# The gated feed-forward product on VectorE planned as two separate work items, for both the routed/shared steps and the dense last sequence

A Trainium2 kernel in raw Bass, reviewed for correctness before it was run.

## The reference

~~~python
import numpy as np
import jax
import jax.numpy as jnp
def _softmax(x, axis=-1):
    return jax.nn.softmax(x, axis=axis)
def _gelu(x):
    return jax.nn.gelu(x, approximate=True)
def _silu(x):
    return jax.nn.silu(x)
def _sigmoid(x):
    return jax.nn.sigmoid(x)
def _layernorm(x, axis=-1, eps=1e-05):
    m = jnp.mean(x, axis=axis, keepdims=True)
    v = jnp.var(x, axis=axis, keepdims=True)
    return (x - m) / jnp.sqrt(v + eps)
def _scatter_add(tgt, idx, src, axis=0):
    return tgt.at[idx].add(src)
def _segment_sum(src, seg, n):
    return jax.ops.segment_sum(src, seg, n)
kernel_name = 'mk_seq_postln_d1_jaxref_r8_7b682f'
def setup_inputs(seed: int=0):
    np.random.seed(seed)
    _w = jnp.asarray
    def _L0_attn_setup():
        import jax, jax.numpy as jnp
        import numpy as np
        D_MODEL = 128
        NUM_HEADS = 16
        D_K = D_MODEL // NUM_HEADS
        ROPE_THETA = 10000.0
        def _apply_rope(t):
            S, dk = (t.shape[-2], t.shape[-1])
            inv_freq = 1.0 / ROPE_THETA ** (jnp.arange(0, dk, 2) / dk)
            angles = jnp.outer(jnp.arange(S), inv_freq)
            cos = jnp.repeat(jnp.cos(angles), 2, axis=-1).astype(t.dtype)
            sin = jnp.repeat(jnp.sin(angles), 2, axis=-1).astype(t.dtype)
            t_even = t[..., 0::2]
            t_odd = t[..., 1::2]
            t_rot = jnp.stack([-t_odd, t_even], axis=-1).reshape(t.shape)
            return t * cos + t_rot * sin
        key = jax.random.key(seed)
        kx, kq, kk, kv, ko = jax.random.split(key, 5)
        B, S = (4, 256)
        std = (2.0 / (D_MODEL + D_MODEL)) ** 0.5
        def w(k):
            return jax.random.truncated_normal(k, -3.0, 3.0, (D_MODEL, D_MODEL), jnp.float32) * std
        return {'x': jax.random.normal(kx, (B, S, D_MODEL), jnp.float32), 'Wq': w(kq), 'Wk': w(kk), 'Wv': w(kv), 'Wo': w(ko)}
    _L0_attn_in = _L0_attn_setup()
    def _L0_ffn_setup():
        import jax, jax.numpy as jnp
        import numpy as np
        D, H, E, K, S = (128, 256, 8, 2, 1)
        B, L = (4, 256)
        key = jax.random.key(seed)
        ks = jax.random.split(key, 9)
        std = 0.02
        return {'x': jax.random.normal(ks[0], (B, L, D), dtype=jnp.float32), 'router_w': jax.random.normal(ks[1], (E, D), dtype=jnp.float32) * std, 'experts_bias': jnp.zeros((E,), dtype=jnp.float32), 'w1': jax.random.normal(ks[2], (E, D, H), dtype=jnp.float32) * std, 'w3': jax.random.normal(ks[3], (E, D, H), dtype=jnp.float32) * std, 'w2': jax.random.normal(ks[4], (E, H, D), dtype=jnp.float32) * std, 'sw1': jax.random.normal(ks[5], (S, D, H), dtype=jnp.float32) * std, 'sw3': jax.random.normal(ks[6], (S, D, H), dtype=jnp.float32) * std, 'sw2': jax.random.normal(ks[7], (S, H, D), dtype=jnp.float32) * std}
    _L0_ffn_in = _L0_ffn_setup()
    _d = {'L0_attn_x': _L0_attn_in['x'], 'L0_attn_Wq': _L0_attn_in['Wq'], 'L0_attn_Wk': _L0_attn_in['Wk'], 'L0_attn_Wv': _L0_attn_in['Wv'], 'L0_attn_Wo': _L0_attn_in['Wo'], 'L0_ffn_router_w': _L0_ffn_in['router_w'], 'L0_ffn_experts_bias': _L0_ffn_in['experts_bias'], 'L0_ffn_w1': _L0_ffn_in['w1'], 'L0_ffn_w3': _L0_ffn_in['w3'], 'L0_ffn_w2': _L0_ffn_in['w2'], 'L0_ffn_sw1': _L0_ffn_in['sw1'], 'L0_ffn_sw3': _L0_ffn_in['sw3'], 'L0_ffn_sw2': _L0_ffn_in['sw2']}
    _x0 = _d['L0_attn_x']
    _d['L0_attn_x'] = jax.random.normal(jax.random.fold_in(jax.random.key(seed), 1), (8, 512, 128), dtype=_x0.dtype)
    del _x0
    return _d
def reference(L0_attn_x, L0_attn_Wq, L0_attn_Wk, L0_attn_Wv, L0_attn_Wo, L0_ffn_router_w, L0_ffn_experts_bias, L0_ffn_w1, L0_ffn_w3, L0_ffn_w2, L0_ffn_sw1, L0_ffn_sw3, L0_ffn_sw2):
    def _L0_attn_ref(x, Wq, Wk, Wv, Wo):
        import jax, jax.numpy as jnp
        import numpy as np
        D_MODEL = 128
        NUM_HEADS = 16
        D_K = D_MODEL // NUM_HEADS
        ROPE_THETA = 10000.0
        def _apply_rope(t):
            S, dk = (t.shape[-2], t.shape[-1])
            inv_freq = 1.0 / ROPE_THETA ** (jnp.arange(0, dk, 2) / dk)
            angles = jnp.outer(jnp.arange(S), inv_freq)
            cos = jnp.repeat(jnp.cos(angles), 2, axis=-1).astype(t.dtype)
            sin = jnp.repeat(jnp.sin(angles), 2, axis=-1).astype(t.dtype)
            t_even = t[..., 0::2]
            t_odd = t[..., 1::2]
            t_rot = jnp.stack([-t_odd, t_even], axis=-1).reshape(t.shape)
            return t * cos + t_rot * sin
        B, S, D = x.shape
        H, dk = (NUM_HEADS, D_K)
        q = jnp.einsum('bsi,io->bso', x, Wq).reshape(B, S, H, dk).swapaxes(1, 2)
        k = jnp.einsum('bsi,io->bso', x, Wk).reshape(B, S, H, dk).swapaxes(1, 2)
        v = jnp.einsum('bsi,io->bso', x, Wv).reshape(B, S, H, dk).swapaxes(1, 2)
        q = _apply_rope(q)
        k = _apply_rope(k)
        scores = jnp.einsum('bhqd,bhkd->bhqk', q, k) / dk ** 0.5
        causal = jnp.tril(jnp.ones((S, S), dtype=bool))
        scores = jnp.where(causal, scores, -jnp.inf)
        attn = jax.nn.softmax(scores, axis=-1)
        out = jnp.einsum('bhqk,bhkd->bhqd', attn, v)
        out = out.swapaxes(1, 2).reshape(B, S, D)
        return jnp.einsum('bsi,io->bso', out, Wo)
    def _L0_ffn_ref(x, router_w, experts_bias, w1, w3, w2, sw1, sw3, sw2):
        import jax, jax.numpy as jnp
        import numpy as np
        D, H, E, K, S = (128, 256, 8, 2, 1)
        B, L = (4, 256)
        b, l, d = x.shape
        xf = x.reshape(-1, d)
        sg = jnp.einsum('td,sdh->tsh', xf, sw1)
        su = jnp.einsum('td,sdh->tsh', xf, sw3)
        shared_out = jnp.einsum('tsh,shd->td', jax.nn.silu(sg) * su, sw2)
        logits = xf @ router_w.T + experts_bias
        rw, sel = jax.lax.top_k(logits, K)
        rw = jax.nn.softmax(rw.astype(jnp.float32), axis=-1).astype(x.dtype)
        cw = (jax.nn.one_hot(sel, E, dtype=x.dtype) * rw[..., None]).sum(axis=1)
        g = jnp.einsum('td,edh->teh', xf, w1)
        u = jnp.einsum('td,edh->teh', xf, w3)
        eo = jax.nn.silu(g) * u
        moe_out = jnp.einsum('te,teh,ehd->td', cw, eo, w2)
        return (moe_out + shared_out).reshape(b, l, d)
    x = L0_attn_x
    x = _layernorm(x + _L0_attn_ref(x, L0_attn_Wq, L0_attn_Wk, L0_attn_Wv, L0_attn_Wo), axis=-1)
    x = _layernorm(x + _L0_ffn_ref(x, L0_ffn_router_w, L0_ffn_experts_bias, L0_ffn_w1, L0_ffn_w3, L0_ffn_w2, L0_ffn_sw1, L0_ffn_sw3, L0_ffn_sw2), axis=-1)
    return x
_drawn_inputs = setup_inputs
def setup_inputs(seed=0):
    import zlib
    import numpy as np
    out = dict(_drawn_inputs(seed))
    spreads = {'L0_ffn_experts_bias': (0.0, 0.8)}
    factors = {'L0_ffn_router_w': 8.0,
     'L0_ffn_w1': 8.0,
     'L0_ffn_w3': 8.0,
     'L0_ffn_w2': 8.0,
     'L0_ffn_sw1': 6.965,
     'L0_ffn_sw3': 6.879,
     'L0_ffn_sw2': 6.885}
    for name, (base, spread) in spreads.items():
        noise = np.random.default_rng([zlib.crc32(name.encode()), seed]).standard_normal(out[name].shape)
        drawn = base * np.exp(spread * noise) if base else spread * noise
        out[name] = jnp.asarray(drawn.astype(out[name].dtype))
    for name, factor in factors.items():
        out[name] = (out[name] * factor).astype(out[name].dtype)
    return out
~~~

## The kernel before

This version passed the check below.

Parts that the change does not touch are left out, as marked.

~~~python
from contextlib import ExitStack
import numpy as np
import concourse.bass as bass
from concourse import mybir
ALU = mybir.AluOpType
ACT = mybir.ActivationFunctionType
F32 = mybir.dt.float32
BF16 = mybir.dt.bfloat16
I32 = mybir.dt.int32
U32 = mybir.dt.uint32
AX_X = mybir.AxisListType.X
P = 128
NEG = -3.0e38
EPS = 1e-5
TWO_ONES = float(np.array([0x3F803F80], np.uint32).view(np.float32)[0])
SLOTS = [(0, 0), (0, 1), (1, 0), (1, 1), (0, 2), (2, 0), (3, 3)]
FIRST = [(6, 1), (0, 1), (2, 1), (5, 1), (1, 1), (3, 1), (0, 0), (1, 0), (4, 0), (4, 1), (2, 0), (3, 0), (5, 0)]
BY_ACT = [(0, 3), (0, 5), (0, 7), (0, 8), (0, 11), (0, 12)]
SORTED = [[0], [1, 2], [3, 4], [5, 6]]
AT = dict(weight_ahead=76.6758, tables=4.6839, fill=-92.6537, fill_step=26.5101, routed0=9.7812, routed1=-2.4771,
          routed2=94.1742, stay=0.5066, values=-6.0437, v=28.6479, rows1=-3.4282, maxima1=-70.9427, heads_T0=-13.9465,
          heads_T1=-146.4493, out_T=8.173, out=-103.0336, ln1_stats=-14.654, ln1=4.2788, x1_T=25.3213, router=35.3098,
          weights=73.6842, load_residual=141.5857, load_x=-38.9539, x_T=-67.1932, project0=-52.9724,
          project1=-59.7359, rope=22.9814, rest=116.8036, low=-83.9468, store_parts=-114.2905, stack0=-83.7348,
          stack1=-47.6884, rows0=-4.6968, maxima0=-79.5766, count=-2.5934, rank=-88.8743, scatter=128.3214,
          scatter_step=0.3553, shared=24.003, shared_step=2.5976, routed=49.6062, margin=1.4161, apart=2.141,
          T=-0.828, tanh=18.0034, glu=-7.352, down=-59.9696, stored=-39.2754, weight_late=17.0329, gather=24.049,
          gather_step=0.0, combine=48.0274, lull_from=-59.7088, lull_to=20.1841, lull=1.5999,
          routed_last_but_one=-1.7702, routed_last=8.4694, apart_last=0.0, gather_last=153.9798,
          gather_step_last=1.0755, combine_last=22.0226, dense=30.4663, dense_step=3.1375, dense_tanh=-11.569,
          dense_glu=66.1028, dense_down=60.2332, dense_mix=-44.1709, dense_weight=-101.7562,
          dense_weight_step=16.4612)
PHASES = 12
LATER = {("act", "T"): (-231.19, -197.78, -432.38, -591.81, -659.48, -656.25, -505.22, -392.93, -156.67, -102.89,
         31.91, -192.47),
         ("act", "dense_tanh"): (259.86, 5.55, 88.3, 123.29, -266.78, 26.21, -94.53, -202.83, -202.46, 138.49, 34.8,
         -229.97),
         ("act", "down"): (503.15, 706.19, 606.53, 390.33, 661.04, 699.08, 784.95, 610.94, 583.32, 497.16, 148.96,
         119.18),
         ("act", "first_act"): (-70.69, -58.42, -81.48, -18.87, -2.13, -35.69, 6.35, -32.88, -52.62, -44.48, -30.03,
# ... lines 41 to 175 left out
         217.7)}
COST = dict(
    pe=dict(x_T=(480, 660), project=(1800, 1970), v=(930, 1080), max_rows=(110, 290), values=(2300, 2390), heads_T=(890, 1060),
            out_T=(490, 630), out=(970, 1160), x1_T=(490, 660), router=(880, 1060), count=(220, 310), rank=(620, 720),
            T=(110, 290), gate=(910, 1080), down=(460, 620), dense_gate=(1720, 1880), dense_down=(1800, 1960), dense_end=(460, 620), score_pair=(235, 410), max_pair=(235, 410)),
    act=dict(x_T=(490, 620), rope=(960, 1080), rest=(960, 1080), store_last=(600, 3600), first_act=(600, 2600), v=(490, 620), values=(490, 620), out=(490, 620),
             x1_T=(490, 620), weights=(110, 220), T=(160, 300), tanh=(275, 410), dense_tanh=(490, 620), down=(173, 300), scores=(480, 620)),
    dve=dict(project=(1200, 1310), max=(690, 800), max_rows=(1085, 1180), rope=(1160, 1250), rest=(1160, 1250),
             low=(1160, 1280), heads_T=(803, 910), ln1_stats=(2120, 2260), ln1=(1030, 1140), router=(1955, 2060),
             weights=(490, 600), count=(560, 660), rank=(1480, 1590), glu=(790, 900), dense_glu=(1280, 1400), mix=(1140, 1260), mix_end=(280, 400), combine=(2340, 2340),
             ln2_stats=(1390, 1510), ln2=(1030, 1140)),
    pool=dict(rope=(2310, 2380), rest=(2090, 2160), low=(2090, 2160), scores=(365, 440), scatter=(1010, 4700),
              gather=(1010, 4700), shared_rows=(415, 480), ln1=(1030, 1090), ln2=(1030, 1090)),
    sp=dict(tables=(1800, 4500), fill=(800, 4500), load_x=(500, 2900), load_residual=(500, 3800), store_parts=(700, 3700), stack=(635, 2900), first=(480, 2500), maxima=(1800, 2950),
            load_rows=(480, 4200), weight=(1000, 4300), store_rows=(480, 3400), out_rows=(480, 3300)))
SMALL = dict(max=0.89, rope=0.55, rest=0.55, low=0.55)
QUARTER = {("dve", "ln2_stats"): 0.36, ("dve", "ln2"): 0.28, ("pool", "ln2"): 0.9, ("sp", "out_rows"): 0.9}
FIRST_ISSUES = 6000
GAP, GAP_LAST, GAP_END = 2600, 1300, 0
HOLD = 1000
SWITCH = 180
HELD = dict(score_pair=4, max_pair=4)
READ = dict(ln1_stats=650, router=450, count=300, rank=900)
PLANNED = []
def build_block(nc, x, wq, wk, wqr, wkr, wv, wo, cos, sin, ident, mask, router, bias, experts, consts, out):
    B, S, D = x.shape
    NE = experts.shape[0]
    E = NE - 1
    W = experts.shape[2]
    H = 16
    DK = D // H
    T = S // P
    SCALE = float(DK) ** -0.5
    KS = 64
    FLAT = len(SLOTS) - 1
    PER_PV = 4
    HH = H // 2
    MAX_UNITS = [[(0, 3, 0)], [(1, 3, 0)], [(0, 2, 0), (0, 0, 3 * P)], [(1, 2, 0), (1, 0, 3 * P)],
                 [(0, 1, 0), (1, 1, 2 * P)]]
    PAIR_UNITS = [[(0, 0, 0)], [(1, 0, 0)], [(0, 1, 0), (0, 3, 3 * P)], [(1, 1, 0), (1, 3, 3 * P)],
                  [(0, 2, 0), (1, 2, 2 * P)]]
    NU = len(PAIR_UNITS)
    NB = NU * (H // 2)
    BLOCKS = H // 4
    LEAD = 3
    GROUPS = H // PER_PV
    UPG = NB // GROUPS
    PRING = 16
    group_of = {s: g for g, members in enumerate(SORTED) for s in members}
    TILES = [2 * len(members) * S // P + E - 1 for members in SORTED]
    NT = max(TILES)
    MOST = max(len(members) for members in SORTED) * T
    LAST, DENSE = B - 1, len(SORTED)
    XQ = 4
    PLACES = 3
    XRING, WRING, YRING, HRING, TRING = 3, 8, 4, 3, 3
    X1RING, ACCRING = 6, 8
    FILL = 3
    FILLS = (NT + FILL - 1) // FILL
# ... lines 235 to 321 left out
    over = NB * LAST + NB
    weighed = max(at for at, _, kind, _ in events if kind == "weight") + 0.01
    for e in range(E):
        at = over + AT["dense"] + AT["dense_step"] * 2 * e
        add(max(over + AT["dense_weight"], weighed) + AT["dense_weight_step"] * e, "weight", DENSE, e)
        for c in range(2):
            now = at + AT["dense_step"] * c
            add(now, "dense_gate", e, c)
            add(now + AT["dense_tanh"], "dense_tanh", e, c)
            add(now + AT["dense_glu"], "dense_glu", e, c)
        if e < E - 1:
            add(at + AT["dense_down"], "dense_down", e)
            add(at + AT["dense_down"] + AT["dense_mix"], "mix", e)
        else:
            for t in range(T):
                add(at + AT["dense_down"] + 0.1 * t, "dense_end", t)
                add(at + AT["dense_down"] + AT["dense_mix"] + 0.1 * t, "mix_end", t)
    end = max(at + AT["dense_down"] + AT["dense_mix"], max(at for at, _, kind, _ in events if kind == "out_rows"))
    for k, kind in enumerate(("ln2_stats", "ln2", "out_rows")):
        for t in range(T):
# ... lines 342 to 344 left out
    steps, last_at = [], None
    for at, _, kind, key in sorted(events):
        if kind == "step":
            last_at = at if last_at is None else max(at, last_at + AT["apart"])
            steps.append((last_at, key))
    for i, (at, key) in enumerate(steps):
        if key[0] == "routed":
            add(at + AT["T"], "T", *key[1:])
        add(at, "gate", i)
        for kind in ("tanh", "glu", "down"):
            add(at + AT[kind], kind, i)
        add(at + AT["stored"], "shared_rows" if key[0] == "shared" else stored_by(key[1])[1], i)
    STEP = [key for _, key in steps]
    step_of = {key: i for i, key in enumerate(STEP)}
    READER = {"out_T": ("act", "out"), "out": ("dve", "ln1_stats"), "max_rows": ("dve", "max_rows"), "router": ("dve", "router"),
              "count": ("dve", "count"), "rank": ("dve", "rank"), "gate": ("dve", "glu"), "project": ("dve", "project"),
              "heads_T": ("dve", "heads_T"), "score_pair": ("act", "scores"), "max_pair": ("dve", "max"),
              "dense_gate": ("dve", "dense_glu"), "dense_down": ("dve", "mix"), "dense_end": ("dve", "mix_end")}
    order_of = {}
    for at, _, kind, key in sorted(events, key=lambda event: event[:2]):
# ... lines 365 to 368 left out
    weight_at = {key: n for n, (_, key) in enumerate(order_of["weight"])}
    shared_at = {i: n for n, i in enumerate(i for i, key in enumerate(STEP) if key[0] == "shared")}
    tiles_in = {g: [(s, t, r) for s in members for t in range(T) for r in range(2)] for g, members in enumerate(SORTED)}
    loads_in = {g: (TILES[g] + XQ - 1) // XQ for g in range(len(SORTED))}
    def uses_of(kind, key):
        engine, reader = READER.get(kind, ("act", kind))
        if kind in ("score_pair", "max_pair"):
            units = [(key[0], 2 * key[1] + pair) for pair in range(2)]
            return [((reader, *unit), (engine, reader, *unit)) for unit in units]
        if kind in ("project", "heads_T", "dense_gate"):
            return [((kind, *key, n), (engine, reader, *key)) for n in range(2)]
        return [((kind, *key), (engine, reader, *key))]
    def weight_read_by(g, k):
        if g < DENSE:
            return ("down", step_of[("routed", g, k)])
        return ("dense_down", k) if k < E - 1 else ("dense_end", T - 1)
    def split(kind, s):
        return [("dve" if s == 0 else "pool", kind, s, n) for n in split_of(s)]
    def stacked_by(s, half):
# ... lines 388 to 397 left out
    def needs(engine, kind, *key):
# ... lines 399 to 458 left out
        if engine == "act":
# ... lines 460 to 465 left out
                return first_needs(*key[1:])
            if kind == "store_last":
                _, g, k = STEP[s]
                return [("act", "down", s)] + [("pool", "gather", g - 2, *tile) for tile in tiles_in.get(g - 2, ()) if k == 0]
            if kind == "out":
                return [("pe", "out_T", s, 0)]
            if kind == "weights":
                return [("dve", "router", s, 0)]
            if kind == "tanh":
                return [("pe", "gate", s), ("dve", "glu", s - 2)]
            if kind == "dense_tanh":
                return [("pe", "dense_gate", *key), ("dve", "dense_glu", s - 1, key[1])]
            if kind == "scores":
                n = NB * s + key[1] - PRING
                return [("pe", "score_pair", s, key[1] // 2), ("pe", "values", n // NB, n % NB // UPG)]
            return [("pe", kind, *key)]
        if engine == "dve":
            if kind == "max":
                return [("pe", "max_pair", s, key[1] // 2)]
            if kind == "rope":
                return [("dve", "project", s, key[1])]
# ... lines 487 to 490 left out
            if kind == "ln1":
                found = [("pool", "ln1", s, 0)]
                if s >= X1RING:
                    g = group_of[s - X1RING]
                    found += [("pool", "scatter", g, *tile) for tile in tiles_in[g]]
                    found += [("pool", "shared_rows", step_of[("shared", s - X1RING, t)]) for t in range(T)]
                return found
            if kind == "weights":
                return [("act", "weights", s, 0)]
            if kind == "glu":
                return [("act", "tanh", s), ("pe", "down", s - HRING)]
            if kind == "combine":
                return [("pool", "gather", group_of[s], s, t, r) for t in range(T) for r in range(2)] + \
                       [("pool", "shared_rows", step_of[("shared", s, t)]) for t in range(T)] + [("dve", "weights", s, 0)]
            if kind == "dense_glu":
                return [("act", "dense_tanh", *key), ("pe", "dense_down", s - 2)]
            if kind == "mix":
                return [("pe", "dense_down", s), ("dve", "weights", LAST, 0)] + \
                       [("pool", "shared_rows", step_of[("shared", LAST, t)]) for t in range(T)]
            if kind == "mix_end":
                return [("pe", "dense_end", s), ("dve", "mix", E - 2)]
            if kind == "ln2_stats":
                return [("dve", "mix_end", key[1]) if s == LAST else ("dve", "combine", *key), ("dve", "ln2", s - 1, T)]
            if kind == "ln2":
                return [("pool", "ln2", *key), ("sp", "out_rows", s - 1, T)]
# ... lines 516 to 576 left out
    def plan():
# ... lines 578 to 606 left out
        while tries:
# ... lines 608 to 612 left out
            for kind, found in queue[engine].items():
# ... lines 614 to 617 left out
                if engine == "pe" and tiled == (kind in ("score_pair", "max_pair")):
                    rank -= AT["stay"]
                if waits[part] or due[part] > now or best is not None and first <= rank:
                    continue
                if kind in ("scatter", "gather"):
# ... lines 623 to 693 left out
    with ExitStack() as ctx:
        def sb(name, shape, dt=F32):
            return ctx.enter_context(nc.sbuf_tensor(name, shape, dt))
        def sem(name):
            return ctx.enter_context(nc.semaphore(name))
# ... lines 699 to 739 left out
        scratch = nc.dram_tensor("parts_scratch", [2, 4, P, S], BF16).ap()
        rows_in = [nc.dram_tensor(f"rows_in{n}", [NT * P, D], F32).ap() for n in range(2)]
        rows_out = [nc.dram_tensor(f"rows_out{n}", [NT * P, D], F32).ap() for n in range(2)]
        ps = ctx.enter_context(nc.psum_tensor("ps", [P, 8, S], F32))
# ... lines 744 to 778 left out
        def full(*use):
            return bank_full[bank_of[use]]
        def free(*use):
            return bank_free[bank_of[use]]
        def filled(*use):
# ... lines 784 to 787 left out
        STACK = 16 * len(SLOTS)
        FIRST_LOADS = 4
        WARM = 10
# ... lines 791 to 806 left out
        def rope_sum(eng, s, n):
            for c in (n,) if n < 2 else range(2):
                for turned in range(2):
                    eng.wait_ge(*drained("project", s, c, turned))
            c = halves(n)
            eng.tensor_tensor(qk[:, c, :], qk[:, c, :], rest[:, c, :], ALU.add).then_inc(qk_sb, 1)
# ... lines 813 to 843 left out
        def store_rows(eng, i):
            _, g, k = STEP[i]
            use = routed_use[(g, k)]
            eng.wait_ge(*drained("down", i))
            if k == 0 and g >= 2:
                for s in SORTED[g - 2]:
# ... lines 850 to 948 left out
        def _(pool):
# ... lines 950 to 972 left out
            def scatter(g, s, t, r):
# ... lines 974 to 981 left out
                pool.indirect_dma_start(
                    out=rows_in[g % 2], out_offset=bass.IndirectOffsetOnAxis(ap=slot[:, r, s, t:t + 1], axis=0),
                    in_=x1[:, s % X1RING, t, :], in_offset=None).then_inc(scattered[g % 2], 16)
            def gather(g, s, t, r):
                if s == SORTED[g][0] and t == 0 and r == 0:
                    for n in range(YRING):
# ... lines 988 to 994 left out
            def add_shared(i):
                _, s, t = STEP[i]
                pool.wait_ge(*drained("down", i))
                if t == 0 and s >= ACCRING:
                    pool.wait_ge(y_sb_done, T * (s - ACCRING + 1))
# ... lines 1000 to 1024 left out
        def _(act):
            def exp_unit(s, v):
# ... lines 1027 to 1031 left out
                act.activation(probs[:, (s * NB + v) % PRING, :], bank("scores", s, v), ACT.Exp, scale=SCALE)\
                   .then_inc(free("scores", s, v), 1)
            def copy_xT(s):
                act.wait_ge(*filled("x_T", s, 0))
                if s >= 2:
                    act.wait_ge(*filled("v", s - 2, 0))
                    for c in range(2):
                        act.wait_ge(*filled("project", s - 2, c, 1))
                act.activation(xT[:, s % 2, :], bank("x_T", s, 0), ACT.Copy).then_inc(free("x_T", s, 0), 1)
            def split_high(s, n):
                if s > 0:
# ... lines 1043 to 1053 left out
            def store_v(s):
# ... lines 1055 to 1059 left out
                act.activation(va[:, :, :, 0:DK], bank("v", s, 0).rearrange("p (t h d) -> p t h d", t=T, h=H),
                               ACT.Copy).then_inc(free("v", s, 0), 1)
            def values_out(s, g):
                act.wait_ge(*filled("values", s, g))
                if g == 0 and s > 0:
                    act.wait_ge(*filled("heads_T", s - 1, 1, 1))
                act.activation(ot[:, g, :], bank("values", s, g), ACT.Copy).then_inc(free("values", s, g), 1)
            def copy_onT(s):
                act.wait_ge(*filled("out_T", s, 0))
                act.activation(onT[:, :], bank("out_T", s, 0), ACT.Copy).then_inc(free("out_T", s, 0), 1)
            def copy_x1T(s):
                act.wait_ge(*filled("x1_T", s, 0))
                if s >= 2:
                    for t in range(T):
                        act.wait_ge(*filled("gate", step_of[("shared", s - 2, t)]))
                act.activation(x1T[:, s % 2, :], bank("x1_T", s, 0), ACT.Copy).then_inc(free("x1_T", s, 0), 1)
            def gap_exp(s):
                act.wait_ge(gap_done, s + 1)
                act.activation(egap[:, :], gap[:, :], ACT.Exp).then_inc(egap_done, 1)
            def copy_rows_T(g, k):
                use = routed_use[(g, k)]
                act.wait_ge(*filled("T", g, k))
                if use >= TRING:
                    act.wait_ge(*filled("gate", step_of[("routed", *routed_key[use - TRING])]))
                act.activation(xgT[:, use % TRING, :], bank("T", g, k)[:, 0:P], ACT.Copy).then_inc(free("T", g, k), 1)
            def half_tanh(i):
                act.wait_ge(*filled("gate", i))
                if i >= 2:
                    act.wait_ge(gate_done, i - 1)
                act.activation(th[:, i % 2, :], bank("gate", i)[:, 0:2 * P], ACT.Tanh, scale=0.5).then_inc(th_done, 1)
            def copy_rows(i):
                act.wait_ge(*filled("down", i))
                if STEP[i][0] == "shared":
                    use = shared_use[i]
                    if use >= 2:
                        act.wait_ge(acc_done, use - 1)
                    act.activation(y_shared[:, use % 2, :], bank("down", i)[:, 0:D], ACT.Copy).then_inc(free("down", i), 1)
                else:
                    use = routed_use[STEP[i][1:]]
                    if use >= YRING:
                        act.wait_ge(rows_stored[use % YRING], 16 * (use // YRING))
                    act.activation(y_routed[:, use % YRING, :], bank("down", i)[:, 0:D], ACT.Copy).then_inc(free("down", i), 1)
            def dense_tanh(e, c):
                n = 2 * e + c
                act.wait_ge(*filled("dense_gate", e, c, 1))
                if e > 0:
                    act.wait_ge(*drained("dense_gate", e - 1, c, 0))
                act.activation(dense_th[:, c, :], bank("dense_gate", e, c, 0), ACT.Tanh, scale=0.5).then_inc(dense_th_done, 1)
            act.wait_ge(setup_p, 1)
            act.activation(egap[:, :], minus_half[:, :], ACT.Exp)
# ... lines 1110 to 1141 left out
        def _(pe):
            def take(*use):
                if nth[use] > 0:
                    pe.wait_ge(free(*use), nth[use])
            def x_transposes(s):
                pe.wait_ge(x_in, s * 16 + 16)
# ... lines 1148 to 1150 left out
                last.then_inc(full("x_T", s, 0), 1)
            def project(s, c):
                pe.wait_ge(*drained("x_T", s, 0))
                for n, w in enumerate(((wq_sb, wqr_sb), (wk_sb, wkr_sb))[c]):
                    take("project", s, c, n)
                    pe.matmul(bank("project", s, c, n), w[:, :], xT[:, s % 2, :], start=True, stop=True)\
                      .then_inc(full("project", s, c, n), 1)
            def project_v(s):
                pe.wait_ge(*drained("x_T", s, 0))
# ... lines 1160 to 1208 left out
            def heads_transposes(s, pair):
                pe.wait_ge(*drained("values", s, GROUPS - 1))
                for n in range(2):
                    t = 2 * pair + n
                    take("heads_T", s, pair, n)
                    for g in range(GROUPS):
                        last = pe.transpose(bank("heads_T", s, pair, n)[:, g * P:(g + 1) * P], ot[:, g, t * P:(t + 1) * P], ident_sb[:, :])
                    last.then_inc(full("heads_T", s, pair, n), 1)
            def out_transposes(s):
                for pair in range(2):
                    for n in range(2):
                        pe.wait_ge(*drained("heads_T", s, pair, n))
                take("out_T", s, 0)
                for t in range(T):
# ... lines 1223 to 1244 left out
            def count_experts(g):
# ... lines 1246 to 1249 left out
                for n, (s, t) in enumerate(tiles):
                    last = pe.matmul(bank("count", g)[0:E, 0:1], both[:, s, t, :], column["ones"][:, 0:1],
                                     start=(n == 0), stop=(n == len(tiles) - 1))
                last.then_inc(full("count", g), 1)
            def rank(g):
                members = SORTED[g]
                n = len(members) * T
# ... lines 1257 to 1268 left out
                pe.matmul(bank("rank", g)[:, MOST * E:MOST * E + E], padded[:, :], column["upto"][0:E, :], start=False, stop=True,
                          skip_group_check=True).then_inc(full("rank", g), 1)
            def rows_transpose(g, k):
                use = rows_use[(g, k // XQ)]
# ... lines 1273 to 1275 left out
            def up_gate(i):
# ... lines 1277 to 1288 left out
                for j in range(4):
                    last = pe.matmul(bank("gate", i)[:, j * P:(j + 1) * P], w[:, j * P:(j + 1) * P], moving,
                                     start=True, stop=True)
                last.then_inc(full("gate", i), 1)
            def down(i):
                if STEP[i][0] == "shared":
                    w = w_shared[:, :]
                else:
                    w = w_tile[:, weight_use[STEP[i][1:]] % WRING, :]
                pe.wait_ge(*drained("gate", i))
                take("down", i)
                for half in range(2):
                    last = pe.matmul(bank("down", i)[:, 0:D], hid[:, i % HRING, half * P:(half + 1) * P],
                                     w[:, (4 + half) * P:(5 + half) * P], start=(half == 0), stop=(half == 1))
                last.then_inc(full("down", i), 1)
            def dense_up_gate(e, c):
                pe.wait_ge(*drained("x1_T", LAST, 0))
                use = weight_use[(DENSE, e)]
                pe.wait_ge(w_here[use % WRING], 16 * (use // WRING + 1))
                for n in range(2):
                    take("dense_gate", e, c, n)
                    pe.matmul(bank("dense_gate", e, c, n), w_tile[:, use % WRING, (2 * n + c) * P:(2 * n + c + 1) * P],
                              x1T[:, LAST % 2, :], start=True, stop=True).then_inc(full("dense_gate", e, c, n), 1)
            def dense_rows(into, e, t):
                use = weight_use[(DENSE, e)]
# ... lines 1314 to 1316 left out
                return last
            def dense_down(e):
                for c in range(2):
                    pe.wait_ge(*drained("dense_gate", e, c, 1))
                take("dense_down", e)
                for t in range(T):
                    last = dense_rows(bank("dense_down", e)[:, t * P:(t + 1) * P], e, t)
                last.then_inc(full("dense_down", e), 1)
            def dense_end(t):
                for c in range(2):
                    pe.wait_ge(*drained("dense_gate", E - 1, c, 1))
                take("dense_end", t)
                dense_rows(bank("dense_end", t)[:, 0:P], E - 1, t).then_inc(full("dense_end", t), 1)
# ... lines 1330 to 1379 left out
        def _(dve):
            def link(ins, semaphore, value):
                ins.then_inc(semaphore, 1)
                dve.wait_ge(semaphore, value)
            def rope_products(s, c):
                if s > 0:
                    dve.wait_ge(part2, split_count(s - 1, 0))
                for n, (dst, table) in enumerate(((qk, cos_sb), (rest, sin_sb))):
                    dve.wait_ge(*filled("project", s, c, n))
                    dve.tensor_tensor(dst[:, c, :], bank("project", s, c, n), table[:, :], ALU.mult)\
                       .then_inc(free("project", s, c, n), 1)
            def max_unit(s, u):
                use = max_use[(s, u)]
# ... lines 1393 to 1396 left out
                for k, i, at in MAX_UNITS[b]:
                    h, w = HH * (block // 2) + HH // 2 * pair + 2 * (block % 2) + k, i * P + P
                    ins = dve.tensor_tensor_reduce(sums[:, use % 2, at:at + w], bank("max", s, u)[:, at:at + w],
                                                   mask_sb[:, S - w:S], -1.0, 3.0e38, ALU.add, ALU.min,
                                                   negmax[:, h:h + 1, i])
                ins.then_inc(free("max", s, u), 1)
            def split_max(s, half):
                k = 2 * s + half
# ... lines 1405 to 1410 left out
                link(dve.tensor_copy(mparts[:, 1, :], mrest[:, :]), max_chain, 3 * k + 3)
                dve.tensor_tensor(mparts[:, 2, :], mrest[:, :], mparts[:, 1, :], ALU.subtract).then_inc(free("max_rows", s, half), 1)
            def normalize(s, pair):
                for n in range(2):
                    dve.wait_ge(*filled("heads_T", s, pair, n))
                    oq = bank("heads_T", s, pair, n).rearrange("p (h c) -> p h c", c=32)
                    ins = dve.reciprocal(rden[:, 2 * pair + n, :], oq[:, :, DK])
                link(ins, rden_done, 2 * s + pair + 1)
                for n in range(2):
                    t = 2 * pair + n
                    oq = bank("heads_T", s, pair, n).rearrange("p (h c) -> p h c", c=32)
                    dve.tensor_tensor(on[:, t, :].rearrange("p (h d) -> p h d", d=DK), oq[:, :, 0:DK],
                                      rden[:, t, :].rearrange("p (h o) -> p h o", o=1).broadcast_to([P, H, DK]),
                                      ALU.mult).then_inc(free("heads_T", s, pair, n), 1)
            def layernorm_stats(n, rows, src, st, m, ve, chain, var_sem):
                for t in range(rows.start, rows.stop):
# ... lines 1427 to 1432 left out
            def layernorm_end(n, rows, src, m, rs, rstd_sem, dst, dst_sem):
                dve.wait_ge(rstd_sem, n + 1)
                for t in range(rows.start, rows.stop):
                    dve.tensor_scalar(dst[:, t, :], src[:, t, :], m[:, t, 0:1], rs[:, t:t + 1],
                                      ALU.subtract, ALU.mult).then_inc(dst_sem, 1)
            def layernorm1_stats(s):
                dve.wait_ge(*filled("out", s, 0))
# ... lines 1440 to 1449 left out
            ROUTE = 6
# ... lines 1451 to 1474 left out
            def route_weights(s):
# ... lines 1476 to 1478 left out
                if s < LAST:
                    dve.tensor_tensor(rw[:, s, :, 1], rw[:, s, :, 0], egap[:, :], ALU.mult).then_inc(rw_done, 1)
                    return
                link(dve.tensor_tensor(rw[:, s, :, 1], rw[:, s, :, 0], egap[:, :], ALU.mult), rw_done, s + 1)
# ... lines 1483 to 1486 left out
            def pad_counts(g):
                n = len(SORTED[g]) * T
                dve.wait_ge(*filled("count", g))
                link(dve.tensor_tensor(above[:, 0:n], bank("count", g)[0:E, 0:1].broadcast_to([E, n]), column["thr"][0:E, 0:n], ALU.is_gt),
                     *drained("count", g))
# ... lines 1492 to 1494 left out
            def place_rows(g):
                members = SORTED[g]
                n = len(members) * T
                s0, s1 = members[0], members[-1] + 1
                dve.wait_ge(*filled("rank", g))
                ranks = bank("rank", g)[:, 0:n * E].rearrange("p (n e) -> p n e", e=E)
                for r in range(2):
# ... lines 1502 to 1506 left out
                    dve.tensor_reduce(slot_f[:, r, 0:n], place[:, r, 0:n, :], AX_X, ALU.add)
                link(dve.tensor_reduce(expert_f[:, 0:TILES[g]], reached[:, 0:TILES[g], :], AX_X, ALU.add), slot_chain, g + 1)
                for r in range(2):
                    ins = dve.tensor_copy(slot[:, r, s0:s1, :].rearrange("p s t -> p (s t)"), slot_f[:, r, 0:n])
                ins.then_inc(slot_done, 1)
                dve.tensor_scalar(expert[:, g % 2, 0:TILES[g]], expert_f[:, 0:TILES[g]], float(E - 1), None, ALU.min)\
                   .then_inc(expert_done, 1)
            def gated(i):
                dve.wait_ge(th_done, i + 1)
                both_halves = bank("gate", i)
                link(dve.scalar_tensor_tensor(out=gate[:, i % 2, :], in0=th[:, i % 2, :], scalar=1.0, in1=both_halves[:, 0:2 * P],
                                              op0=ALU.add, op1=ALU.mult), gate_done, i + 1)
                if i >= HRING:
                    dve.wait_ge(*filled("down", i - HRING))
                if STEP[i][0] == "shared":
                    dve.scalar_tensor_tensor(out=hid[:, i % HRING, :], in0=gate[:, i % 2, :], scalar=0.5, in1=both_halves[:, 2 * P:4 * P],
                                             op0=ALU.mult, op1=ALU.mult).then_inc(free("gate", i), 1)
                else:
                    dve.tensor_tensor(hid[:, i % HRING, :], gate[:, i % 2, :], both_halves[:, 2 * P:4 * P], ALU.mult)\
                       .then_inc(free("gate", i), 1)
            def dense_gated(e, c):
                n = 2 * e + c
                dve.wait_ge(dense_th_done, n + 1)
                link(dve.scalar_tensor_tensor(out=dense_gate[:, c, :], in0=dense_th[:, c, :], scalar=1.0,
                                              in1=bank("dense_gate", e, c, 0), op0=ALU.add, op1=ALU.mult),
                     *drained("dense_gate", e, c, 0))
                if e >= 2:
                    dve.wait_ge(*filled("dense_down", e - 2))
                dve.tensor_tensor(dense_hid[:, 2 * (e % 2) + c, :], dense_gate[:, c, :], bank("dense_gate", e, c, 1), ALU.mult)\
                   .then_inc(free("dense_gate", e, c, 1), 1)
            def mix(e, t, rows):
                return dve.scalar_tensor_tensor(out=acc[:, LAST % ACCRING, t, :], in0=rows, scalar=cw[:, 0, t, e:e + 1],
                                                in1=acc[:, LAST % ACCRING, t, :], op0=ALU.mult, op1=ALU.add)
            def mix_tiles(e):
                dve.wait_ge(*filled("dense_down", e))
                dve.wait_ge(acc_done, T * (LAST + 1))
                if e > 0:
                    dve.wait_ge(*drained("dense_down", e - 1))
                for t in range(T):
                    ins = mix(e, t, bank("dense_down", e)[:, t * P:(t + 1) * P])
                ins.then_inc(free("dense_down", e), 1)
            def mix_end(t):
                dve.wait_ge(*filled("dense_end", t))
                dve.wait_ge(*drained("dense_down", E - 2))
                link(mix(E - 1, t, bank("dense_end", t)[:, 0:P]), *drained("dense_end", t))
            def combine(s):
                dve.wait_ge(gathered[s % 2], 16 * 2 * T * (s // 2 + 1))
                dve.wait_ge(acc_done, T * (s + 1))
# ... lines 1555 to 1568 left out
            for kind, key in line("dve"):
# ... lines 1570 to 1590 left out
                    layernorm1_end(key[0])
                elif kind == "router":
                    route(key[0])
                elif kind == "weights":
                    route_weights(key[0])
                elif kind == "count":
                    pad_counts(*key)
                elif kind == "rank":
                    place_rows(*key)
                elif kind == "glu":
                    gated(*key)
                elif kind == "combine":
                    combine(key[0])
                elif kind == "dense_glu":
                    dense_gated(*key)
                elif kind == "mix":
                    mix_tiles(*key)
                elif kind == "mix_end":
                    mix_end(*key)
                elif kind == "ln2_stats":
                    layernorm2_stats(*key)
                elif kind == "ln2":
                    layernorm2_end(*key)
_INS = ["x", "wq", "wk", "wqr", "wkr", "wv", "wo", "cos", "sin", "ident", "mask", "router", "bias", "experts", "consts"]
def kernel(L0_attn_x, L0_attn_Wq, L0_attn_Wk, L0_attn_Wv, L0_attn_Wo, L0_ffn_router_w, L0_ffn_experts_bias,
# ... lines 1616 to 1619 left out
    B, S, D = L0_attn_x.shape
    H, E = 16, L0_ffn_w1.shape[0]
# ... lines 1622 to 1637 left out
    wide = lambda row: np.tile(np.asarray(row, np.float32), (P, 1))
# ... lines 1639 to 1654 left out
    args = [nc.dram_tensor(f"in_{k}", arrays[f"in_{k}"].shape, mybir.dt.from_np(arrays[f"in_{k}"].dtype),
                           kind="ExternalInput").ap() for k in _INS]
    out = nc.dram_tensor("out", (B, S, D), F32, kind="ExternalOutput").ap()
# ... lines 1658 to 1661 left out
~~~

## The change

Each gated product was one planned VectorE item holding two dependent instructions, the second stalled on the first through `link`. The change makes them two planned kinds, `gated`/`glu` and `dense_gated`/`dense_glu`, so that the planner can put other VectorE work into the gap. The immediate wait becomes semaphore waits at the head of each half, and the planner's costs, needs and bank readers are restated to match. In the dense part, the bank holding the gate projection is now released in the plan by the first half rather than by the whole product.

~~~diff
--- before.py
+++ after.py
@@ -23,13 +23,13 @@
           weights=73.6842, load_residual=141.5857, load_x=-38.9539, x_T=-67.1932, project0=-52.9724,
           project1=-59.7359, rope=22.9814, rest=116.8036, low=-83.9468, store_parts=-114.2905, stack0=-83.7348,
           stack1=-47.6884, rows0=-4.6968, maxima0=-79.5766, count=-2.5934, rank=-88.8743, scatter=128.3214,
           scatter_step=0.3553, shared=24.003, shared_step=2.5976, routed=49.6062, margin=1.4161, apart=2.141,
-          T=-0.828, tanh=18.0034, glu=-7.352, down=-59.9696, stored=-39.2754, weight_late=17.0329, gather=24.049,
+          T=-0.828, tanh=18.0034, gated=-7.352, glu=-7.352, down=-59.9696, stored=-39.2754, weight_late=17.0329, gather=24.049,
           gather_step=0.0, combine=48.0274, lull_from=-59.7088, lull_to=20.1841, lull=1.5999,
           routed_last_but_one=-1.7702, routed_last=8.4694, apart_last=0.0, gather_last=153.9798,
           gather_step_last=1.0755, combine_last=22.0226, dense=30.4663, dense_step=3.1375, dense_tanh=-11.569,
-          dense_glu=66.1028, dense_down=60.2332, dense_mix=-44.1709, dense_weight=-101.7562,
+          dense_gated=66.1028, dense_glu=66.1028, dense_down=60.2332, dense_mix=-44.1709, dense_weight=-101.7562,
           dense_weight_step=16.4612)
 PHASES = 12
 LATER = {("act", "T"): (-231.19, -197.78, -432.38, -591.81, -659.48, -656.25, -505.22, -392.93, -156.67, -102.89,
          31.91, -192.47),
@@ -181,9 +181,9 @@
     act=dict(x_T=(490, 620), rope=(960, 1080), rest=(960, 1080), store_last=(600, 3600), first_act=(600, 2600), v=(490, 620), values=(490, 620), out=(490, 620),
              x1_T=(490, 620), weights=(110, 220), T=(160, 300), tanh=(275, 410), dense_tanh=(490, 620), down=(173, 300), scores=(480, 620)),
     dve=dict(project=(1200, 1310), max=(690, 800), max_rows=(1085, 1180), rope=(1160, 1250), rest=(1160, 1250),
              low=(1160, 1280), heads_T=(803, 910), ln1_stats=(2120, 2260), ln1=(1030, 1140), router=(1955, 2060),
-             weights=(490, 600), count=(560, 660), rank=(1480, 1590), glu=(790, 900), dense_glu=(1280, 1400), mix=(1140, 1260), mix_end=(280, 400), combine=(2340, 2340),
+             weights=(490, 600), count=(560, 660), rank=(1480, 1590), gated=(335, 455), glu=(335, 430), dense_gated=(600, 720), dense_glu=(600, 700), mix=(1140, 1260), mix_end=(280, 400), combine=(2340, 2340),
              ln2_stats=(1390, 1510), ln2=(1030, 1140)),
     pool=dict(rope=(2310, 2380), rest=(2090, 2160), low=(2090, 2160), scores=(365, 440), scatter=(1010, 4700),
               gather=(1010, 4700), shared_rows=(415, 480), ln1=(1030, 1090), ln2=(1030, 1090)),
     sp=dict(tables=(1800, 4500), fill=(800, 4500), load_x=(500, 2900), load_residual=(500, 3800), store_parts=(700, 3700), stack=(635, 2900), first=(480, 2500), maxima=(1800, 2950),
@@ -327,8 +327,9 @@
         for c in range(2):
             now = at + AT["dense_step"] * c
             add(now, "dense_gate", e, c)
             add(now + AT["dense_tanh"], "dense_tanh", e, c)
+            add(now + AT["dense_gated"], "dense_gated", e, c)
             add(now + AT["dense_glu"], "dense_glu", e, c)
         if e < E - 1:
             add(at + AT["dense_down"], "dense_down", e)
             add(at + AT["dense_down"] + AT["dense_mix"], "mix", e)
@@ -350,9 +351,9 @@
     for i, (at, key) in enumerate(steps):
         if key[0] == "routed":
             add(at + AT["T"], "T", *key[1:])
         add(at, "gate", i)
-        for kind in ("tanh", "glu", "down"):
+        for kind in ("tanh", "gated", "glu", "down"):
             add(at + AT[kind], kind, i)
         add(at + AT["stored"], "shared_rows" if key[0] == "shared" else stored_by(key[1])[1], i)
     STEP = [key for _, key in steps]
     step_of = {key: i for i, key in enumerate(STEP)}
@@ -374,9 +375,11 @@
         engine, reader = READER.get(kind, ("act", kind))
         if kind in ("score_pair", "max_pair"):
             units = [(key[0], 2 * key[1] + pair) for pair in range(2)]
             return [((reader, *unit), (engine, reader, *unit)) for unit in units]
-        if kind in ("project", "heads_T", "dense_gate"):
+        if kind == "dense_gate":
+            return [((kind, *key, n), ("dve", ("dense_gated", "dense_glu")[n], *key)) for n in range(2)]
+        if kind in ("project", "heads_T"):
             return [((kind, *key, n), (engine, reader, *key)) for n in range(2)]
         return [((kind, *key), (engine, reader, *key))]
     def weight_read_by(g, k):
         if g < DENSE:
@@ -471,11 +474,11 @@
                 return [("pe", "out_T", s, 0)]
             if kind == "weights":
                 return [("dve", "router", s, 0)]
             if kind == "tanh":
-                return [("pe", "gate", s), ("dve", "glu", s - 2)]
+                return [("pe", "gate", s), ("dve", "gated", s - 2)]
             if kind == "dense_tanh":
-                return [("pe", "dense_gate", *key), ("dve", "dense_glu", s - 1, key[1])]
+                return [("pe", "dense_gate", *key), ("dve", "dense_gated", s - 1, key[1])]
             if kind == "scores":
                 n = NB * s + key[1] - PRING
                 return [("pe", "score_pair", s, key[1] // 2), ("pe", "values", n // NB, n % NB // UPG)]
             return [("pe", kind, *key)]
@@ -496,15 +499,19 @@
                     found += [("pool", "shared_rows", step_of[("shared", s - X1RING, t)]) for t in range(T)]
                 return found
             if kind == "weights":
                 return [("act", "weights", s, 0)]
+            if kind == "gated":
+                return [("act", "tanh", s), ("dve", "glu", s - 2)]
             if kind == "glu":
-                return [("act", "tanh", s), ("pe", "down", s - HRING)]
+                return [("dve", "gated", s), ("pe", "down", s - HRING)]
             if kind == "combine":
                 return [("pool", "gather", group_of[s], s, t, r) for t in range(T) for r in range(2)] + \
                        [("pool", "shared_rows", step_of[("shared", s, t)]) for t in range(T)] + [("dve", "weights", s, 0)]
+            if kind == "dense_gated":
+                return [("act", "dense_tanh", *key), ("dve", "dense_glu", s - 1, key[1])]
             if kind == "dense_glu":
-                return [("act", "dense_tanh", *key), ("pe", "dense_down", s - 2)]
+                return [("dve", "dense_gated", *key), ("pe", "dense_down", s - 2)]
             if kind == "mix":
                 return [("pe", "dense_down", s), ("dve", "weights", LAST, 0)] + \
                        [("pool", "shared_rows", step_of[("shared", LAST, t)]) for t in range(T)]
             if kind == "mix_end":
@@ -1512,25 +1519,31 @@
                 dve.tensor_scalar(expert[:, g % 2, 0:TILES[g]], expert_f[:, 0:TILES[g]], float(E - 1), None, ALU.min)\
                    .then_inc(expert_done, 1)
             def gated(i):
                 dve.wait_ge(th_done, i + 1)
-                both_halves = bank("gate", i)
-                link(dve.scalar_tensor_tensor(out=gate[:, i % 2, :], in0=th[:, i % 2, :], scalar=1.0, in1=both_halves[:, 0:2 * P],
-                                              op0=ALU.add, op1=ALU.mult), gate_done, i + 1)
+                if i >= 2:
+                    dve.wait_ge(*drained("gate", i - 2))
+                dve.scalar_tensor_tensor(out=gate[:, i % 2, :], in0=th[:, i % 2, :], scalar=1.0, in1=bank("gate", i)[:, 0:2 * P],
+                                         op0=ALU.add, op1=ALU.mult).then_inc(gate_done, 1)
+            def hidden(i):
+                dve.wait_ge(gate_done, i + 1)
                 if i >= HRING:
                     dve.wait_ge(*filled("down", i - HRING))
+                up = bank("gate", i)[:, 2 * P:4 * P]
                 if STEP[i][0] == "shared":
-                    dve.scalar_tensor_tensor(out=hid[:, i % HRING, :], in0=gate[:, i % 2, :], scalar=0.5, in1=both_halves[:, 2 * P:4 * P],
+                    dve.scalar_tensor_tensor(out=hid[:, i % HRING, :], in0=gate[:, i % 2, :], scalar=0.5, in1=up,
                                              op0=ALU.mult, op1=ALU.mult).then_inc(free("gate", i), 1)
                 else:
-                    dve.tensor_tensor(hid[:, i % HRING, :], gate[:, i % 2, :], both_halves[:, 2 * P:4 * P], ALU.mult)\
-                       .then_inc(free("gate", i), 1)
+                    dve.tensor_tensor(hid[:, i % HRING, :], gate[:, i % 2, :], up, ALU.mult).then_inc(free("gate", i), 1)
             def dense_gated(e, c):
                 n = 2 * e + c
                 dve.wait_ge(dense_th_done, n + 1)
-                link(dve.scalar_tensor_tensor(out=dense_gate[:, c, :], in0=dense_th[:, c, :], scalar=1.0,
-                                              in1=bank("dense_gate", e, c, 0), op0=ALU.add, op1=ALU.mult),
-                     *drained("dense_gate", e, c, 0))
+                if e > 0:
+                    dve.wait_ge(*drained("dense_gate", e - 1, c, 1))
+                dve.scalar_tensor_tensor(out=dense_gate[:, c, :], in0=dense_th[:, c, :], scalar=1.0,
+                                         in1=bank("dense_gate", e, c, 0), op0=ALU.add, op1=ALU.mult).then_inc(free("dense_gate", e, c, 0), 1)
+            def dense_hidden(e, c):
+                dve.wait_ge(*drained("dense_gate", e, c, 0))
                 if e >= 2:
                     dve.wait_ge(*filled("dense_down", e - 2))
                 dve.tensor_tensor(dense_hid[:, 2 * (e % 2) + c, :], dense_gate[:, c, :], bank("dense_gate", e, c, 1), ALU.mult)\
                    .then_inc(free("dense_gate", e, c, 1), 1)
@@ -1596,14 +1609,18 @@
                 elif kind == "count":
                     pad_counts(*key)
                 elif kind == "rank":
                     place_rows(*key)
+                elif kind == "gated":
+                    gated(*key)
                 elif kind == "glu":
-                    gated(*key)
+                    hidden(*key)
                 elif kind == "combine":
                     combine(key[0])
+                elif kind == "dense_gated":
+                    dense_gated(*key)
                 elif kind == "dense_glu":
-                    dense_gated(*key)
+                    dense_hidden(*key)
                 elif kind == "mix":
                     mix_tiles(*key)
                 elif kind == "mix_end":
                     mix_end(*key)
~~~

## The check

The check is the build for the chip, then a run in the instruction-level simulator with its race detector on. The run must end, and the outputs must be finite and agree with the reference within bounds. The ways it can end:

A. it passes
B. a data race: two accesses to the same memory (SBUF, PSUM or DRAM) that nothing orders, a PSUM bank conflict among them
C. a semaphore race: a wait that different increments can meet, or an increment or clear that is not ordered with a wait and can change what the wait sees
D. deadlock or hang: instructions wait on each other for ever, whether the build finds the cycle, the simulator stops, or the run times out
E. NaN or inf turns up in an output or on the way
F. wrong values: finite, but they differ from the reference by more than the check allows
G. a read of memory that was never written or still holds another tile's data, or an access out of bounds
H. the build refuses the kernel: no space, an operand or instruction that the hardware rules do not allow, or a check of the builder such as low-precision accumulation
I. the chip stops the program with an error

## The review, before the run

**`gate[:, i % 2, :]` (two slots).** `gated(i)` writes it and `hidden(i)` reads it.
- The read follows `dve.wait_ge(gate_done, i + 1)`. `gate_done` rises once per `gated`, on one engine and in step order, so the value i+1 means step i.
- Reuse is the new danger, because `gated(i)` may now be queued ahead of other items. It waits `drained("gate", i - 2)`, which only `hidden(i-2)` raises.
- Example: `gated(2)` rewrites slot 0 only after `hidden(0)` has completed. Safe.

**`th[:, i % 2, :]`.** `half_tanh(i)` waits `gate_done >= i - 1`, which is the increment of `gated(i-2)`, the only reader of that slot. For i=2 the value is 1, from `gated(0)`. Dropping the `link` does not weaken this, since the increment still rides on the reading instruction.

**PSUM bank of `gate`.** ACT reads columns 0:2P, then `gated` reads 0:2P, then `hidden` reads 2P:4P. `free("gate", i)` is still raised once, by `hidden`, which waited for `gated`, which waited for `th_done`. PE's `take` therefore comes after all three reads. The count per use is unchanged, so `nth` values stay right.

**`hid` (HRING = 3).** `hidden(i)` keeps `filled("down", i - HRING)`, and `down(i)` still waits `drained("gate", i)`.

**Dense banks.**
- Bank 0 of (e,c) is raised by `dense_gated` and bank 1 by `dense_hidden`, one increment each. `uses_of` now names those readers in that order.
- Bank 0 can go back to PE between the halves. `dense_hidden` reads only bank 1 and SBUF, so this is harmless.
- Visibility of bank 1 runs through `dense_tanh`, which waits `filled("dense_gate", e, c, 1)`. Then come `dense_th_done`, `dense_gated` and `drained(..., 0)`.
- If bank 0's counter has moved further by the time `dense_hidden` waits, the `>=` still holds. The later increments are ordered behind this one through PE's `take`.

**`dense_gate[:, c, :]` and `dense_th[:, c, :]`.** The first is rewritten after `drained("dense_gate", e - 1, c, 1)`, its reader's increment. The second is rewritten after `drained(..., e - 1, c, 0)`, raised by `dense_gated`. `dense_hid` keeps its wait on `filled("dense_down", e - 2)`; e-2 is at most 5 and `dense_down` exists for 0 to 6.

**Deadlock: plan needs against emitted waits.**
- `gated` needs `tanh(i)` and `glu(i-2)`; it waits for exactly those.
- `glu` needs `gated(i)` and `down(i-3)`; it waits for the same.
- `tanh` needs `gated(i-2)`, matching `gate_done`.
- `dense_gated` needs `dense_tanh(e,c)` and `dense_glu(e-1,c)`; `dense_glu` needs `dense_gated` and `dense_down(e-2)`; `dense_tanh` needs `dense_gated(e-1,c)`. All match.
- Negative indices use the same form as the old `("dve", "glu", s - 2)`, which was already accepted.
- Every wait of the new halves is backed by a need, so the planned order is valid for these waits.

**Order within a kind.** Steps have non-decreasing times and all `gated` items carry the same offset, so they leave in step order. The dense keys run (0,0), (0,1), (1,0) and so on, matching `n + 1` on `dense_th_done`.

**Dispatch and names.** Both new kinds have `AT`, `COST["dve"]` and dispatch entries. `glu` goes to `hidden` and `dense_glu` to `dense_hidden`, with the right key lengths. `READER["gate"]` stays `glu`, the last reader.

**Numerics and operands.** The instructions, operands, dtypes and 0.5 factors are unchanged. Nothing new is read before it is written.

**Least trusted place.** The planner itself is only partly shown. `LATER` gets no `("dve", "gated")` or `("dve", "dense_gated")` row, so the lookup must tolerate a missing kind. Bank assignment is greedy and is now replanned. `dense_gate` takes two banks while `dense_glu(e)` needs `dense_down(e-2)` to find one, so a bad ranking could fill all eight banks. Releasing bank 0 earlier relaxes that pressure: a single free bank suits `dense_down` but not `dense_gate`. `gate` banks follow the same release rule as before.

Chances: A 86%, B 3%, C 2%, D 4%, E 0.5%, F 1%, G 0.5%, H 2.5%, I 0.5%.

Forecast: A

## The result

The version passed the check.

## An earlier try

An earlier version of this change failed with a data race:

~~~text
RaceCondition: Single-core race (core 0)
WRITE(gate) without proper synchronization with prior op READ(gate) which is DVE instruction #813, but this WRITE is only synchronized with DVE instructions through #812.
Prior Instruction I-11439 : DVE TensorScalarPtr wait:S[bank_full2]>=47 out=[dt.float32@hid_set+256:[[768, 128], [1, 256]]] in=[dt.float32@gate_set+256:[[512, 128], [1, 256]], 0.5, dt.float32@ps_set+3840:[[4096, 128], [1, 256]]] op0=AluOpType.mult reverse0=False op1=AluOpType.mult reverse1=False apply_transpose=False is_tensor_scalar_addr=False is_scalar_tensor_tensor=True is_tensor_tensor_scan=False negate_second_output=False  update:S[bank_free7]++1
Current Instruction I-11448 : DVE TensorScalarPtr wait:S[th_done]>=22 out=[dt.float32@gate_set+256:[[512, 128], [1, 256]]] in=[dt.float32@th_set+256:[[512, 128], [1, 256]], 1, dt.float32@ps_set+512:[[4096, 128], [1, 256]]] op0=AluOpType.add reverse0=False op1=AluOpType.mult reverse1=False apply_transpose=False is_tensor_scalar_addr=False is_scalar_tensor_tensor=True is_tensor_tensor_scan=False negate_second_output=False  update:S[gate_done]++1
~~~

From that version to this one:

~~~diff
--- before.py
+++ after.py
@@ -1514,33 +1514,37 @@
                     dve.tensor_reduce(slot_f[:, r, 0:n], place[:, r, 0:n, :], AX_X, ALU.add)
                 link(dve.tensor_reduce(expert_f[:, 0:TILES[g]], reached[:, 0:TILES[g], :], AX_X, ALU.add), slot_chain, g + 1)
                 for r in range(2):
                     ins = dve.tensor_copy(slot[:, r, s0:s1, :].rearrange("p s t -> p (s t)"), slot_f[:, r, 0:n])
                 ins.then_inc(slot_done, 1)
                 dve.tensor_scalar(expert[:, g % 2, 0:TILES[g]], expert_f[:, 0:TILES[g]], float(E - 1), None, ALU.min)\
                    .then_inc(expert_done, 1)
             def gated(i):
                 dve.wait_ge(th_done, i + 1)
+                if i >= 2:
+                    dve.wait_ge(*drained("gate", i - 2))
                 dve.scalar_tensor_tensor(out=gate[:, i % 2, :], in0=th[:, i % 2, :], scalar=1.0, in1=bank("gate", i)[:, 0:2 * P],
                                          op0=ALU.add, op1=ALU.mult).then_inc(gate_done, 1)
             def hidden(i):
                 dve.wait_ge(gate_done, i + 1)
                 if i >= HRING:
                     dve.wait_ge(*filled("down", i - HRING))
                 up = bank("gate", i)[:, 2 * P:4 * P]
                 if STEP[i][0] == "shared":
                     dve.scalar_tensor_tensor(out=hid[:, i % HRING, :], in0=gate[:, i % 2, :], scalar=0.5, in1=up,
                                              op0=ALU.mult, op1=ALU.mult).then_inc(free("gate", i), 1)
                 else:
                     dve.tensor_tensor(hid[:, i % HRING, :], gate[:, i % 2, :], up, ALU.mult).then_inc(free("gate", i), 1)
             def dense_gated(e, c):
                 n = 2 * e + c
                 dve.wait_ge(dense_th_done, n + 1)
+                if e > 0:
+                    dve.wait_ge(*drained("dense_gate", e - 1, c, 1))
                 dve.scalar_tensor_tensor(out=dense_gate[:, c, :], in0=dense_th[:, c, :], scalar=1.0,
                                          in1=bank("dense_gate", e, c, 0), op0=ALU.add, op1=ALU.mult).then_inc(free("dense_gate", e, c, 0), 1)
             def dense_hidden(e, c):
                 dve.wait_ge(*drained("dense_gate", e, c, 0))
                 if e >= 2:
                     dve.wait_ge(*filled("dense_down", e - 2))
                 dve.tensor_tensor(dense_hid[:, 2 * (e % 2) + c, :], dense_gate[:, c, :], bank("dense_gate", e, c, 1), ALU.mult)\
                    .then_inc(free("dense_gate", e, c, 1), 1)
             def mix(e, t, rows):
~~~

## Which parts matter

Each of these was run through the same check:

- the change without its part at lines 1530 to 1605 (from `link(dve.scalar_tensor_tensor(out=dense_gate[:, c, :], in0=dense_th[:,`) of the kernel before: deadlocked ("DeadlockException: Deadlock detected! / simulate(): machine quiescent with 17 timeline(s) still parked — deadlock: /   core 0 I-10795: parked on SemWait { wait: SyncWait { sync_type: semaphore, id: 123, ant_name: Some("bank_free0"), wait_mode: sem_ge_imm, wait_value: Some(24), wait_reg: None }, receive_overhead_ns: 7 }")

## Why

**Reuse of `gate[:, i % 2, :]`.** This is the place that decides the result, and the earlier try shows it.
- The refused write waits `th_done>=22`. The code waits `dve.wait_ge(th_done, i + 1)`, so it is `gated(21)`, writing slot 1 (`gate_set+256`).
- The unordered read also uses slot 1. It writes `hid_set+256` (slot 1 of three), has the scalar 0.5 of a shared step and updates `bank_free7`. `hidden(19)` fits: 19 % 2 = 1 and 19 % 3 = 1.
- Without the new wait, `gated(21)` waits on `th_done` alone. `half_tanh(21)` waits `gate_done` at 20, which `gated(19)` raises. That chain reaches the first half of step 19 and not the second, which reads `gate`.
- The new `dve.wait_ge(*drained("gate", i - 2))` waits on the increment carried by `hidden(i - 2)`, the reader itself.

The message lists the read as the prior instruction, so the DVE stream already had it first. The planner's need `("dve", "glu", s - 2)` gives that order, but the detector does not count program order on VectorE as completion.

**Why the old kernel did not need that wait.** Its item waited at once on its own first instruction through `link`. The `link` in step i-1 came after the second instruction of step i-2 in the DVE stream, so waiting on the later instruction covered the earlier read. Once split, `gated(i-1)` may be issued before `hidden(i-2)`, or the wait on it, now in `hidden(i-1)`, may come after `gated(i)`; either way that cover can vanish. This is inferred; the planned order around steps 19 to 21 is not shown.

**Dense reuse.** `dense_gate[:, c, :]` has the same shape of hazard. Of the releases of `e - 1`, `dense_tanh` waits only for that of bank 0, by `dense_gated`; the reader is `dense_hidden`. The wait on `drained("dense_gate", e - 1, c, 1)` names that reader. The two waits arrived together and the race named only `gate`, so the dense one alone is not run.

**Release of the banks.** `free("gate", i)` is still raised once per step, by the last reader. For `dense_gate`, bank 0 is released by the first half and bank 1 by the second, and `uses_of` names those readers. Had it kept one reader for both, the plan would have misstated when bank 0 comes free; not run.

**Bodies, dispatch and plan must agree.** The run without lines 1530 to 1605 deadlocked.
- Read plainly, that range takes in the dispatch as well as the dense body. The restored dispatch sends `glu` to `gated(*key)`, and the kind `gated` matches no branch.
- On DVE the stream then holds `gated(0)`, `gated(1)`, `gated(2)`. The last waits for `drained("gate", 0)`. Its increment sits in `hidden(0)`, which is emitted neither before nor after it.
- On PE, any `take` that follows `gate(0)` in the same bank waits for that same missing release. The parked wait on `bank_free0` at 24 fits, but whose wait it is and which release is short are not shown.
- This would be a missing increment and not a cycle. If the part left the `glu` dispatch in place, the cause lies in the dense half instead.

**Plan against waits.** Each new emitted wait has a matching need: `gated` on `tanh` and `glu(s - 2)`, `glu` on `gated` and `down(s - HRING)`, and likewise for the dense pair. The run ended, so the replanned streams and bank choices were consistent.

**Not settled.** The evidence does not show how much gap the planner fills, nor whether other plans would expose the dense wait.

## On a chip

The race detector faults an unordered write after a read on one engine. The VectorE page of the Trainium skill measures stale data only for a same-engine read after write, so whether the earlier try would go wrong on a chip is open. Nothing shown ran this version on a chip.

## The review in hindsight

The review was right, and the deciding step was the first one: "Reuse is the new danger, because `gated(i)` may now be queued ahead of other items. It waits `drained("gate", i - 2)`, which only `hidden(i-2)` raises." The earlier try failed exactly where that wait was absent.

The dense counterpart was closed in the same way, by naming "its reader's increment". The match of planner needs with emitted waits also held, since the run ended.

One thin spot is that the review said only that dropping `link` does not weaken the ordering of `th`. It did not say that `link` had also covered the reuse of `gate`, which is the reason the added wait on `drained("gate", i - 2)` is needed. The conclusion does not suffer from this.

## What to carry to other kernels

When one item that waits on its own first instruction is split in two, list every buffer that wait protected by accident, above all the reuse of ring slots. Then check that the next writer of a slot is ordered, by a wait or an explicit drain, after the slot's last reader on each engine that reads it: an increment carried by that reader or by a later compute instruction of its engine serves; an increment from the slot's previous writer does not cover such a reader. Planned order on the same engine did not satisfy the race detector here. Bodies, dispatch branches and planner needs have to change together, as the deadlock in the run with a part left out suggests.
